# Cross-attention layers with mixture-of-experts, ternary and spline feed-forward blocks

A Trainium2 kernel in raw Bass, and a series of changes to it. Each change is traced through the code, then its result is given.

The kernel keeps the activations of four batches in `x` and runs eight layers in turn: attention at 0, 2, 4 and 6, and feed-forward blocks at 1, 3, 5 and 7. The vector engine normalises and adds residuals, GpSimd supplies `rstd`, the tensor engine transposes and multiplies into eight PSUM banks, and the scalar engine moves results out of PSUM and applies activation functions. The sync engine loads constants under grouped semaphores, streams expert weights through two-slot rings and stores the output from two slots of `o7`. Counting semaphores order the engines: most waits are for a running total built from the batch index and from tables such as `res_before` and `chunk_before`. Drains order dependent instructions within one engine.

## The inputs

The reference program's inputs, by name, type and shape:

~~~text
x: float32 [4, 512, 128]
ctx_1024: float32 [4, 32, 128]
mask_B_ik0: int32 [4]
mask_Bx1xSxS2_bk1: bool [4, 1, 512, 32]
L0_xattn_Wq: float32 [128, 512]
L0_xattn_Wk: float32 [128, 512]
L0_xattn_Wv: float32 [128, 512]
L0_xattn_Wo: float32 [512, 128]
L0_xattn_bo: float32 [128]
L0_ffn_gate_w: float32 [8, 128]
L0_ffn_gate_b: float32 [8]
L0_ffn_expert_bias: float32 [8]
L0_ffn_w1: float32 [8, 128, 512]
L0_ffn_b1: float32 [8, 512]
L0_ffn_w2: float32 [8, 512, 128]
L0_ffn_b2: float32 [8, 128]
L1_xattn_Wq: float32 [128, 128]
L1_xattn_Wk: float32 [128, 128]
L1_xattn_Wv: float32 [128, 128]
L1_xattn_Wo: float32 [128, 128]
L1_ffn_gate: float32 [128, 16]
L1_ffn_W1: float32 [16, 128, 256]
L1_ffn_b1: float32 [16, 256]
L1_ffn_W2: float32 [16, 256, 128]
L1_ffn_b2: float32 [16, 128]
L2_xattn_Wq: float32 [128, 128]
L2_xattn_bq: float32 [128]
L2_xattn_Wk: float32 [128, 128]
L2_xattn_bk: float32 [128]
L2_xattn_Wv: float32 [128, 128]
L2_xattn_bv: float32 [128]
L2_xattn_Wo: float32 [128, 128]
L2_xattn_bo: float32 [128]
L2_ffn_fast_b: float32 [16, 16]
L2_ffn_w_fc: float32 [512, 128]
L2_ffn_w_proj: float32 [128, 512]
L2_ffn_u: float32 [512, 16]
L2_ffn_v: float32 [16, 128]
L2_ffn_gate: float32 []
L3_xattn_Wq: float32 [128, 128]
L3_xattn_Wk: float32 [128, 128]
L3_xattn_Wv: float32 [128, 128]
L3_xattn_Wo: float32 [128, 128]
L3_ffn_signatures_raw: float32 [64, 128]
L3_ffn_knot_values: float32 [8]
L3_ffn_temperature: float32 [1]
L3_ffn_compress_w1: float32 [128, 32]
L3_ffn_compress_b1: float32 [32]
L3_ffn_compress_w2: float32 [32, 2]
L3_ffn_compress_b2: float32 [2]
L3_ffn_spline_w1: float32 [64, 2, 16]
L3_ffn_spline_b1: float32 [64, 16]
L3_ffn_spline_w2: float32 [64, 16, 1]
L3_ffn_spline_b2: float32 [64, 1]
L3_ffn_directions: float32 [64, 128]
L3_ffn_norm_gamma: float32 [128]
L3_ffn_norm_beta: float32 [128]
L3_ffn_output_scale: float32 [1]
~~~

## The kernel

This version passes the check below. Parts that the changes do not touch are left out, as marked.

~~~python
from contextlib import ExitStack
import concourse.bass as bass
from concourse import mybir
F32 = mybir.dt.float32
U8 = mybir.dt.uint8
ALU = mybir.AluOpType
ACT = mybir.ActivationFunctionType
AX_X = mybir.AxisListType.X
P = 128
B, S, D = 4, 512, 128
W = S // P
SK = 32
H0, DH0, KW = 8, 64, 8
H, DH = 16, 8
HC = 4
VC = HC * DH + HC
EPS = 1e-5
BIG = 3.0e38
MOE = {1: (8, 4), 3: (16, 2)}
NEG3 = -1.0e9 * DH ** 0.5
KNOTS = 8
CL, TPC = 8, 8
NT = CL * TPC
GRID = 16
TAB = 4 * GRID + 1 + D
COMP = 32
def build(nc, A, out):
    ctx = ExitStack()
    with ctx:
        def sb(name, cols, parts=P, dt=F32):
            return ctx.enter_context(nc.sbuf_tensor(name, [parts, cols], dt))
        def sem(name):
            return ctx.enter_context(nc.semaphore(name))
        x = sb("x", B * S)
        bank = [ctx.enter_context(nc.psum_tensor(f"bank{i}", [P, 512], F32)) for i in range(8)]
        xT_ps, q_ps, s_ps, e_ps, y_ps = bank[0], bank[1], bank[2:4], bank[4:6], bank[7]
        o_ps = [bank[6], bank[1]]
        ident = sb("ident", P)
        ones = sb("ones", P)
        onerow = sb("onerow", P, parts=1)
        mask16 = sb("mask16", H)
        mask4 = sb("mask4", HC)
        desc = sb("desc", 16)
        mhalf = sb("mhalf", W)
        stats = sb("stats", W * 6)
        mv = sb("mv", W * 2)
        veps = sb("veps", W)
        rstd = sb("rstd", W)
        xn = sb("xn", S)
        xnT = sb("xnT", S)
        ctxT = sb("ctxT", B * SK)
        peT = sb("peT", SK)
        hcT = sb("hcT", B * SK)
        ctxR = sb("ctxR", B * P)
        wk0, wv0 = sb("wk0", 512), sb("wv0", 512)
# ... lines 56 to 65 left out
        AL = (2, 4, 6)
# ... lines 67 to 165 left out
        s_y = sem("s_y")
        s_res = sem("s_res")
        s_s0, s_sub0, s_exp0, s_p0, s_pP0, s_pT0 = (sem(n) for n in (
            "s_s0", "s_sub0", "s_exp0", "s_p0", "s_pP0", "s_pT0"))
# ... lines 170 to 172 left out
        s_gate = sem("s_gate")
        s_gP = sem("s_gP")
        s_gT = sem("s_gT")
        s_all = sem("s_all")
        s_w = {l: [sem(f"s_w{l}_{i}") for i in range(2)] for l in MOE}
        s_h = sem("s_h")
        s_hr = sem("s_hr")
        s_my = sem("s_my")
        s_free = sem("s_free")
        s_h5, s_r5, s_q5 = sem("s_h5"), sem("s_r5"), sem("s_q5")
        s_sc, s_hc7, s_hg7, s_cp7, s_cb7, s_th7 = (sem(n) for n in (
            "s_sc", "s_hc7", "s_hg7", "s_cp7", "s_cb7", "s_th7"))
        s_sg, s_ex, s_oh, s_ohP, s_ohT, s_tb, s_o7 = (sem(n) for n in (
            "s_sg", "s_ex", "s_oh", "s_ohP", "s_ohT", "s_tb", "s_o7"))
        s_out = [sem(f"s_out{i}") for i in range(2)]
        def tile_of(buf, i, n=P):
            return buf[:, i * n:(i + 1) * n]
        def batch_of(b):
            return x[:, bass.ds(b * S, S)]
        res_before = {0: 0, 1: 4, 2: 8, 3: 12, 4: 16, 5: 20, 6: 24}
        att_before = {2: 0, 4: 4, 6: 8}
        moe_before = {1: 0, 3: 4}
        unit_before = {1: 0, 3: 8 * B}
        chunk_before = {1: 0, 3: 8 * B * 4}
        loads = {}
        block = ctx.enter_context(nc.Block())
        @block.sync
        def _(sp):
            def load(s, dst, src):
                sp.dma_start(dst, src).then_inc(s, 16)
                loads[s.name] = loads.get(s.name, 0) + 16
            def rows(src, n=P):
                return src.partition_broadcast(n)
# ... lines 206 to 245 left out
            load(s_c5, gate5[:, :], rows(A["gate5"]))
            load(s_c7, raw[:, :], A["rawT"])
            load(s_c7, cw1[:, :], A["L3_ffn_compress_w1"])
            load(s_c7, cb1[:, :], A["cb1"])
            load(s_c7, cw2[:, :], A["L3_ffn_compress_w2"])
            load(s_c7, cb2[:, :], rows(A["L3_ffn_compress_b2"]))
            load(s_c7, table[:, :], A["table"])
            load(s_c7, knots[:, :], rows(A["L3_ffn_knot_values"]))
            load(s_c7, temp[:, 0:1], rows(A["L3_ffn_temperature"]))
            load(s_c7, oscale[:, :], rows(A["L3_ffn_output_scale"]))
            load(s_c7, gamma[:, :], rows(A["L3_ffn_norm_gamma"]))
            load(s_c7, beta[:, :], rows(A["L3_ffn_norm_beta"]))
            for l in MOE:
                E, C = MOE[l]
                w1v = A[f"w1_{l}"].rearrange("e p f -> p e f")
                w2v = A[f"w2_{l}"].rearrange("e p f -> p e f")
                def expert(e, slot):
                    n = C * P
                    sp.dma_start(tile_of(ring1[l], slot, n), w1v[:, bass.ds(e, 1), :].rearrange("p e f -> p (e f)")).then_inc(s_w[l][slot], 16)
                    sp.dma_start(tile_of(ring2[l], slot, n), w2v[:, bass.ds(e, 1), :].rearrange("p e f -> p (e f)")).then_inc(s_w[l][slot], 16)
                expert(0, 0)
                expert(1, 1)
                with sp.Fori(1, E // 2) as i:
                    for slot in range(2):
                        sp.wait_ge(s_my, i * (2 * B) + (unit_before[l] + B * (slot - 1)))
                        expert(i * 2 + slot, slot)
            for b in range(B):
                sp.wait_ge(s_o7, b + 1)
                sp.dma_start(out[b].rearrange("(w p) f -> p w f", p=P),
                             tile_of(o7, b % 2, S).rearrange("p (w f) -> p w f", w=W)).then_inc(s_out[b % 2], 16)
            for i in range(2):
                sp.wait_ge(s_out[i], 32)
        @block.gpsimd
        def _(pool):
            nc.gpsimd.memset(mhalf[:, :], -0.5).then_inc(s_free, 2)
            nc.gpsimd.memset(onerow[:, :], 1.0).then_inc(s_set, 1)
            nc.gpsimd.memset(vZ[:, :], 0.0).then_inc(s_set, 1)
            nc.gpsimd.memset(neg3[:, :], NEG3).then_inc(s_set, 1)
            nc.gpsimd.memset(cap6[:, :], BIG).then_inc(s_set, 1)
            pool.wait_ge(s_set, 4)
            pool.wait_ge(s_free, 2)
            def power(n):
                pool.wait_ge(s_var, n + 1)
                nc.gpsimd.tensor_tensor(rstd[:, :], veps[:, :], mhalf[:, :], ALU.pow).then_inc(s_rstd, 1)
            def keep(n, b, l):
                pool.wait_ge(s_xnT, n + 1)
                nc.gpsimd.tensor_copy(xnT_all[:, bass.ds(b * S, S)], xnT[:, :]).then_inc(s_all, 1)
            power(0)
            with pool.Fori(0, B) as b:
                power(b + 1)
            for l in (1, 3):
                with pool.Fori(0, B - 1) as b:
                    keep(b + 4 * l, b, l)
                    power(b + (4 * l + 1))
                keep(4 * l + 3, 3, l)
                power(4 * l + 4)
                with pool.Fori(0, B) as b:
                    power(b + (4 * l + 5))
            with pool.Fori(0, 2 * B) as b:
                power(b + 21)
            with pool.Fori(0, B - 1) as b:
                power(b * 2 + 29)
                power(b * 2 + 30)
            power(35)
        @block.vector
        def _(dve):
            v = nc.vector
            def bn(src, var_n):
                for w in range(W):
                    v.bn_stats(stats[:, w * 6:w * 6 + 6], src(w))
                dve.drain()
                for w in range(W):
                    v.bn_aggr(mv[:, 2 * w:2 * w + 2], stats[:, w * 6:w * 6 + 6])
                dve.drain()
                v.tensor_scalar_add(veps[:, :], mv[:, 1:2 * W:2], EPS).then_inc(s_var, 1)
            def norm(n, b, var_n=None):
                var_n = n if var_n is None else var_n
                dve.drain()
                bn(lambda w: x[:, bass.ds(b * S + w * P, P)], var_n)
                dve.wait_ge(s_rstd, var_n + 1)
                if not (isinstance(n, int) and n == 0):
                    dve.wait_ge(s_xT, n)
                for w in range(W):
                    i = v.tensor_scalar(tile_of(xn, w), x[:, bass.ds(b * S + w * P, P)], mv[:, 2 * w:2 * w + 1],
                                        rstd[:, w:w + 1], ALU.subtract, ALU.mult)
                i.then_inc(s_xn, 1)
            def add_y(layer, b):
                k = res_before[layer]
                dve.wait_ge(s_y, b + (k + 1))
                v.tensor_tensor(batch_of(b), batch_of(b), y_ps[:, :], ALU.add).then_inc(s_res, 1)
            dve.wait_ge(s_c0, loads["s_c0"])
            v.tensor_tensor(hcT[:, :].rearrange("p (b j) -> p b j", b=B), ctxT[:, :].rearrange("p (b j) -> p b j", b=B),
                            peT[:, :].unsqueeze(1).to_broadcast([P, B, SK]), ALU.add)
            v.tensor_copy(ctxR[:, :].rearrange("p (b r j) -> p b r j", b=B, r=HC),
                          ctxT[:, :].rearrange("p (b j) -> p b j", b=B).unsqueeze(2).to_broadcast([P, B, HC, SK])).then_inc(s_hc, 1)
            dve.wait_ge(s_pp, 1)
            v.tensor_copy(kT0[:, :], bank[0][:, :]).then_inc(s_pv, 1)
# ... lines 343 to 356 left out
            for g in range(4):
                dve.wait_ge(s_pp, 5 + g)
                v.tensor_copy(VW0[:, g * 512:(g + 1) * 512], bank[4 + g][0:64, :]).then_inc(s_pv, 1)
            dve.wait_ge(s_ca, loads["s_ca"])
            v.copy_predicated(cap6[:, :], mask_u8[:, :], neg3[:, :])
            for i_l, l in enumerate(AL):
# ... lines 363 to 370 left out
                v.tensor_tensor(vb[:, :, 0:HC * DH].rearrange("p t (h d) -> p t h d", h=HC),
                                bank[1][:, :].rearrange("p (t h d) -> p t h d", h=HC, d=DH),
                                mask4[:, :].unsqueeze(1).unsqueeze(3).to_broadcast([P, B * 4, HC, DH]), ALU.mult)
                v.tensor_copy(vb[:, :, HC * DH:VC], mask4[:, :].unsqueeze(1).to_broadcast([P, B * 4, HC])).then_inc(s_pv, 1)
            dve.wait_ge(s_c5, loads["s_c5"])
            def ternary(wt, s0, parts):
                n = 512 // parts
# ... lines 378 to 401 left out
            v.scalar_tensor_tensor(wfcT[:, :], bank[3][:, :], gate5[:, 0:1], wfcT[:, :], ALU.mult, ALU.add).then_inc(s_pv, 1)
            dve.wait_ge(s_c7, loads["s_c7"])
            v.tensor_scalar(sgq[:, 0:NT], raw[:, :], 0.3, None, ALU.is_gt)
            v.tensor_scalar(sgq[:, NT:2 * NT], raw[:, :], -0.3, None, ALU.is_lt)
# ... lines 406 to 451 left out
            def scores(l, n, w):
                t = n * 4 + w
                sp_ = s_ps[w % 2][:, :].rearrange("p (h j) -> p h j", h=H)
                m = mx[:, (w % 2) * H:(w % 2 + 1) * H]
                dve.wait_ge(s_s, t + 1)
                return t, sp_, m
            def max_sub(l, k, b, w):
                t = (b + k) * W + w
                s = s_ps[w % 2][:, :].rearrange("p (h j) -> p h j", h=H)
                m = mx[:, (w % 2) * H:(w % 2 + 1) * H]
                dve.wait_ge(s_s, t + 1)
                if l == 4 and w == 0:
                    v.tensor_tensor(s[0:SK], s[0:SK], cap4[0:SK, :].unsqueeze(1).to_broadcast([SK, H, SK]), ALU.min)
                    dve.drain()
                if l == 6:
                    v.tensor_tensor(s, s, cap6[:, bass.ds((b * W + w) * SK, SK)].unsqueeze(1).to_broadcast([P, H, SK]), ALU.min)
                    dve.drain()
                v.tensor_reduce(m, s, AX_X, ALU.max)
                dve.drain()
                v.tensor_tensor(tile_of(e_sb, w % 2, 512).rearrange("p (h j) -> p h j", h=H), s,
                                m.unsqueeze(2).to_broadcast([P, H, SK]), ALU.subtract).then_inc(s_sub, 1)
            def normalise(l, k, b, w):
                t = (b + k) * W + w
                o = o_ps[w % 2][:, 0:4 * VC].rearrange("p (c v) -> p c v", c=4)
                r = rs[:, (w % 2) * H:(w % 2 + 1) * H].rearrange("p (c h) -> p c h", c=4)
                dve.wait_ge(s_o, t + 1)
                v.reciprocal(r, o[:, :, HC * DH:VC])
                dve.drain()
                v.tensor_tensor(tile_of(on, w).rearrange("p (c h d) -> p c h d", c=4, h=HC),
                                o[:, :, 0:HC * DH].rearrange("p c (h d) -> p c h d", h=HC),
                                r.unsqueeze(3).to_broadcast([P, 4, HC, DH]), ALU.mult).then_inc(s_on, 1)
            def attention(l, b):
                k = att_before[l]
                max_sub(l, k, b, 0)
                max_sub(l, k, b, 1)
                max_sub(l, k, b, 2)
                normalise(l, k, b, 0)
                max_sub(l, k, b, 3)
                normalise(l, k, b, 1)
                norm(b + (4 * l + 1), (b + 1) % B)
                normalise(l, k, b, 2)
                normalise(l, k, b, 3)
                add_y(l, b)
# ... lines 495 to 508 left out
            def gating(l, b, more):
                E, C = MOE[l]
                k = moe_before[l]
                w_ = [P, W, E]
                def three(buf):
                    return buf[:, 0:W * E].rearrange("p (w e) -> p w e", w=W)
                logit = q_ps[:, 0:W * E].rearrange("p (w e) -> p w e", w=W)
                gout = gates[l][:, bass.ds(b * (W * E), W * E)].rearrange("p (w e) -> p w e", w=W)
                dve.wait_ge(s_g, b + (k + 1))
                if l == 1:
                    v.tensor_tensor(three(gv), logit, gb[:, :].unsqueeze(1).to_broadcast(w_), ALU.add)
                    dve.drain()
                    v.tensor_tensor(three(gv), three(gv), eb[:, :].unsqueeze(1).to_broadcast(w_), ALU.add)
                    dve.drain()
                    first_largest(three(ge), three(gv), E, gred)
                    v.tensor_copy(gout, three(ge))
                    v.tensor_copy(three(gr), three(ge)).then_inc(s_gate, 1)
                else:
                    v.tensor_reduce(gred[:, 0:W], logit, AX_X, ALU.max)
                    dve.drain()
                    v.tensor_tensor(three(gv), logit, gred[:, 0:W].unsqueeze(2).to_broadcast(w_), ALU.subtract).then_inc(s_gsub, 1)
                    dve.wait_ge(s_gexp, b + 1)
                    v.tensor_reduce(gred[:, 0:W], three(gv), AX_X, ALU.add)
                    dve.drain()
                    v.reciprocal(gred[:, W:2 * W], gred[:, 0:W])
                    dve.drain()
                    v.tensor_tensor(three(gr), three(gv), gred[:, W:2 * W].unsqueeze(2).to_broadcast(w_), ALU.mult)
                    dve.drain()
                    v.tensor_copy(three(gv), three(gr))
                    dve.drain()
                    for k_ in range(3):
                        one = gsel if k_ == 0 else ge
                        first_largest(three(one), three(gv), E, gred)
                        if k_ < 2:
                            v.scalar_tensor_tensor(three(gv), three(one), -2.0, three(gv), ALU.mult, ALU.add)
                        if k_ > 0:
                            v.tensor_tensor(three(gsel), three(gsel), three(ge), ALU.add)
                        dve.drain()
                    v.tensor_tensor(three(gr), three(gr), three(gsel), ALU.mult)
                    dve.drain()
                    v.tensor_reduce(gred[:, 0:W], three(gr), AX_X, ALU.add)
                    dve.drain()
                    v.tensor_scalar(gred[:, W:2 * W], gred[:, 0:W], 1e-12, None, ALU.max)
                    dve.drain()
                    v.reciprocal(gred[:, 0:W], gred[:, W:2 * W])
                    dve.drain()
                    v.tensor_tensor(gout, three(gr), gred[:, 0:W].unsqueeze(2).to_broadcast(w_), ALU.mult)
                    v.tensor_tensor(three(ge), three(gr), gred[:, 0:W].unsqueeze(2).to_broadcast(w_), ALU.mult)
                    dve.drain()
                    v.tensor_copy(three(gr), three(ge)).then_inc(s_gate, 1)
                if more:
                    norm(b + (4 * l + 1), b + 1)
                add_y(l, b)
            def experts(l):
                E, C = MOE[l]
# ... lines 564 to 575 left out
            def moe(l):
                with dve.Fori(0, B - 1) as b:
                    gating(l, b, True)
                gating(l, B - 1, False)
                experts(l)
                norm(4 * l + 4, 0)
            dve.wait_ge(s_cm, loads["s_cm"])
            moe(1)
            with dve.Fori(0, B) as b:
# ... lines 585 to 588 left out
            with dve.Fori(0, B) as b:
                for c in range(4):
                    r = tile_of(r5, c % 2, S)
                    dve.wait_ge(s_r5, b * 4 + (c + 1))
                    v.tensor_tensor(tile_of(h_sb, c, S), r, r, ALU.mult).then_inc(s_q5, 1)
                with_b = (b + 1) % B
                norm(b + 21, with_b)
# ... lines 596 to 598 left out
            def c7_(i, n=CL):
                return c7[:, i * W * 8:(i + 1) * W * 8]
# ... lines 601 to 622 left out
            def splines(b, more):
                n_sc = CL + NT
                sc_ps = q_ps[:, 0:W * n_sc]
                dve.wait_ge(s_sc, b + 1)
                v.tensor_scalar(sc7[:, :], sc_ps, temp[:, 1:2], 88.0, ALU.mult, ALU.min).then_inc(s_sg, 1)
                dve.wait_ge(s_ex, b + 1)
                v.tensor_scalar(sc7[:, :], sc7[:, :], 1.0, None, ALU.add)
                dve.drain()
# ... lines 631 to 636 left out
                def four(i):
                    return c7_(i).rearrange("p (w n) -> p w n", w=W)
# ... lines 639 to 651 left out
                for w in range(W):
                    i = v.tensor_tensor(one7[:, w * NT:(w + 1) * NT].rearrange("p (c t) -> p c t", t=TPC),
                                        four(2)[:, w].unsqueeze(2).to_broadcast([P, CL, TPC]),
                                        four(3)[:, w].unsqueeze(1).to_broadcast([P, CL, TPC]), ALU.mult)
                i.then_inc(s_oh, 1)
                cp = comp7[:, 0:2 * W].rearrange("p (w i) -> p w i", w=W)
                dve.wait_ge(s_cp7, b + 1)
                v.tensor_tensor(cp, bank[3][:, 0:2 * W].rearrange("p (w i) -> p w i", w=W),
                                cb2[:, :].unsqueeze(1).to_broadcast([P, W, 2]), ALU.add).then_inc(s_cb7, 1)
                dve.wait_ge(s_th7, b + 1)
                dve.wait_ge(s_tb, b + 1)
                def row(w, a, n):
                    return bank[4 + w // 2][:, (w % 2) * TAB + a:(w % 2) * TAB + a + n]
                def g(w):
                    return g7[:, w * GRID:(w + 1) * GRID]
                def co(w, i):
                    return comp7[:, 2 * W + 2 * w + i:2 * W + 2 * w + i + 1]
# ... lines 669 to 691 left out
                    v.tensor_scalar(tile_of(y7, w), tile_of(y7, w), mv[:, 2 * w:2 * w + 1], rstd[:, w:w + 1], ALU.subtract, ALU.mult)
                dve.drain()
                if more:
                    norm(b + 29, b + 1, b * 2 + 30)
                wide = [P, W, D]
                def w3(a):
                    return a.rearrange("p (w f) -> p w f", w=W)
                v.tensor_tensor(w3(z7[:, :]), w3(y7[:, :]), gamma[:, :].unsqueeze(1).to_broadcast(wide), ALU.mult)
                dve.drain()
                v.tensor_tensor(w3(z7[:, :]), w3(z7[:, :]), beta[:, :].unsqueeze(1).to_broadcast(wide), ALU.add)
                dve.drain()
                if isinstance(b, int) and b >= 2:
                    dve.wait_ge(s_out[b % 2], 16)
                v.tensor_tensor(tile_of(o7, b % 2, S), z7[:, :], batch_of(b), ALU.add).then_inc(s_o7, 1)
            for b in range(B):
                splines(b, b < B - 1)
        @block.scalar
        def _(act):
            a = nc.scalar
            def copy_xT(n):
                act.wait_ge(s_xT, n + 1)
                a.copy(xnT[:, :], xT_ps[:, :]).then_inc(s_xnT, 1)
            act.wait_ge(s_ca, loads["s_ca"])
            for i, l in enumerate(AL):
                act.wait_ge(s_pp, 9 + 2 * i)
                if i:
                    act.wait_ge(s_pv, 8 + 2 * i - 1)
                if l == 4:
                    a.activation(kT[:, :], bank[0][:, 0:P], ACT.Identity, bias=bk[:, 0:1]).then_inc(s_pa, 1)
                else:
                    a.copy(kT[:, :], bank[0][:, 0:P]).then_inc(s_pa, 1)
            copy_xT(0)
            def windows(b):
                act.wait_ge(s_sub0, b + 1)
                a.activation(p0[:, :], p0[:, :], ACT.Exp, scale=DH0 ** -0.5).then_inc(s_exp0, 1)
                copy_xT(b + 1)
                act.wait_ge(s_pP0, b + 1)
                a.copy(pT0[:, :], e_ps[0][0:64, :]).then_inc(s_pT0, 1)
            with act.Fori(0, B) as b:
                windows(b)
            def attention(l, b):
                n = b + 4 * l
                k = att_before[l]
                scale = 1.0 if l == 2 else DH ** -0.5
                def exp(w):
                    act.wait_ge(s_sub, (b + k) * W + (w + 1))
                    e = tile_of(e_sb, w % 2, 512)
                    a.activation(e, e, ACT.Exp, scale=scale).then_inc(s_exp, 1)
                def copy(w):
                    act.wait_ge(s_e, (b + k) * W + (w + 1))
                    a.copy(tile_of(eT, w % 2, 512), e_ps[w % 2][:, :]).then_inc(s_eT, 1)
                act.wait_ge(s_q, b + (k + 1))
                if l == 4:
                    a.activation(qT[:, :], q_ps[:, :], ACT.Identity, bias=bq[:, 0:1]).then_inc(s_qT, 1)
                else:
                    a.copy(qT[:, :], q_ps[:, :]).then_inc(s_qT, 1)
                exp(0)
                exp(1)
                copy(0)
                exp(2)
                copy(1)
                exp(3)
                copy_xT(n + 1)
                copy(2)
                copy(3)
                act.wait_ge(s_oP, b + (k + 1))
                a.copy(oT[:, :], y_ps[:, :]).then_inc(s_oT, 1)
            def moe(l):
                E, C = MOE[l]
                k = moe_before[l]
                def gating(b, more):
                    if l == 3:
                        act.wait_ge(s_gsub, b + 1)
                        a.activation(gv[:, 0:W * E], gv[:, 0:W * E], ACT.Exp).then_inc(s_gexp, 1)
                    if more:
                        act.wait_ge(s_all, b + (k + 1))
                        copy_xT(b + (4 * l + 1))
                    act.wait_ge(s_gP, b + (k + 1))
                    a.copy(gT[0:E, :], e_ps[0][0:E, :]).then_inc(s_gT, 1)
                with act.Fori(0, B - 1) as b:
                    gating(b, True)
                gating(B - 1, False)
                with act.Fori(0, E) as e:
                    act.drain()
                    a.copy(b1e[:, 0:C], b1[l][:, bass.ds(e * C, C)])
                    act.drain()
                    for b in range(B):
                        for c in range(C):
                            i = e * (B * C) + (chunk_before[l] + b * C + c)
                            act.wait_ge(s_h, i + 1)
                            hb = bank[2 + (b * C + c) % 4]
                            a.activation(h_sb[:, ((b % 2) * 4 + c) * S:((b % 2) * 4 + c + 1) * S], hb[:, :], ACT.Relu,
                                         bias=b1e[:, c:c + 1]).then_inc(s_hr, 1)
                act.wait_ge(s_all, k + 4)
                copy_xT(4 * l + 4)
            def loop_attention(l):
                with act.Fori(0, B) as b:
                    attention(l, b)
            act.wait_ge(s_cm, loads["s_cm"])
            moe(1)
            loop_attention(2)
            moe(3)
            loop_attention(4)
            with act.Fori(0, B) as b:
                for c in range(4):
                    act.wait_ge(s_h5, b * 4 + (c + 1))
                    if c >= 2:
                        act.wait_ge(s_q5, b * 4 + (c - 1))
                    else:
                        act.wait_ge(s_q5, b * 4 + 0)
                    a.activation(tile_of(r5, c % 2, S), bank[2 + c][:, :], ACT.Relu).then_inc(s_r5, 1)
                copy_xT(b + 21)
            loop_attention(6)
            def splines(b, more):
                act.wait_ge(s_sg, b + 1)
                a.activation(sc7[:, :], sc7[:, :], ACT.Exp).then_inc(s_ex, 1)
                act.wait_ge(s_hc7, b + 1)
                a.activation(h7[:, :], bank[2][0:COMP, :], ACT.Gelu, bias=cb1[:, 0:1]).then_inc(s_hg7, 1)
                act.wait_ge(s_ohP, b + 1)
                a.copy(oneT7[:, :], bank[6][0:NT, :]).then_inc(s_ohT, 1)
                act.wait_ge(s_cb7, b + 1)
                a.activation(comp7[:, 2 * W:4 * W], comp7[:, 0:2 * W], ACT.Tanh).then_inc(s_th7, 1)
                if more:
                    copy_xT(b + 29)
            act.wait_ge(s_c7, loads["s_c7"])
            for b in range(B):
                splines(b, b < B - 1)
        @block.tensor
        def _(pe):
            mm = nc.tensor.matmul
            pe.wait_ge(s_c0, loads["s_c0"])
            pe.wait_ge(s_hc, 1)
            for c in range(4):
                i = mm(tile_of(bank[0], c), tile_of(wk0, c), hcT[:, :], start=True, stop=True)
            i.then_inc(s_pp, 1)
            for c in range(4):
                i = mm(tile_of(bank[1], c), tile_of(wv0, c), hcT[:, :], start=True, stop=True)
            i.then_inc(s_pp, 1)
            pe.wait_ge(s_pv, 1)
# ... lines 831 to 838 left out
            for t in range(B * W):
                for c in range(4):
                    i = mm(tile_of(bank[4 + t // 4], t % 4)[0:64], vz[:, c, t, :], tile_of(wo0, c), start=(c == 0), stop=(c == 3))
                if t % 4 == 3:
                    i.then_inc(s_pp, 1)
            pe.wait_ge(s_ca, loads["s_ca"])
            for n, l in enumerate(AL):
                if n:
                    pe.wait_ge(s_pa, n)
                mm(bank[0][:, 0:P], wk[l][:, :], ctxT[:, :], start=True, stop=True).then_inc(s_pp, 1)
                if n:
                    pe.wait_ge(s_pv, 8 + 2 * n)
# ... lines 851 to 854 left out
                i.then_inc(s_pp, 1)
            pe.wait_ge(s_c5, loads["s_c5"])
            for n in range(2):
                pe.wait_ge(s_pv, 15 + n)
                for c in range(4):
                    i = nc.tensor.transpose(tile_of(bank[n], c), tile_of(ab, c), ident[:, :])
                i.then_inc(s_pp, 1)
            mm(bank[2][0:16, 0:P], fbT[:, :], v5[:, :], start=True, stop=True).then_inc(s_pp, 1)
            pe.wait_ge(s_pv, 17)
            mm(bank[3][:, :], t1[:, :], u5T[:, :], start=True, stop=True).then_inc(s_pp, 1)
            pe.wait_ge(s_pv, 19)
            def transposes(n):
                pe.wait_ge(s_xn, n + 1)
                if not (isinstance(n, int) and n == 0):
                    pe.wait_ge(s_xnT, n)
                for w in range(W):
                    i = nc.tensor.transpose(tile_of(xT_ps, w), tile_of(xn, w), ident[:, :])
                i.then_inc(s_xT, 1)
            def bias_then(layer):
                if layer in bo_row:
                    mm(y_ps[:, :], onerow[0:1, :], bo_row[layer][0:1, :], start=True, stop=False, skip_group_check=True)
            def y_matmul(layer, w, lhsT, rhs, first=True, last=True):
                biased = layer in bo_row
                return mm(tile_of(y_ps, w), lhsT, rhs, start=(first and not biased), stop=last, skip_group_check=biased)
            transposes(0)
            def windows(b):
# ... lines 881 to 884 left out
                transposes(b + 1)
                pe.wait_ge(s_res, b)
                pe.wait_ge(s_p0, b + 1)
                bias_then(0)
                for w in range(W):
                    i = nc.tensor.transpose(e_ps[0][0:64, w * P:(w + 1) * P], p0[:, w * 64:(w + 1) * 64], ident[:, :])
                i.then_inc(s_pP0, 1)
                pe.wait_ge(s_pT0, b + 1)
# ... lines 893 to 897 left out
            def attention(l, b):
                n = b + 4 * l
                k = att_before[l]
                def s(w):
                    t = (b + k) * W + w
                    mm(s_ps[w % 2][:, :], tile_of(qT, w), kB[l][:, bass.ds(b * 512, 512)], start=True, stop=True).then_inc(s_s, 1)
                def e(w):
                    t = (b + k) * W + w
                    pe.wait_ge(s_exp, t + 1)
                    for c in range(4):
                        i = nc.tensor.transpose(tile_of(e_ps[w % 2], c), e_sb[:, (w % 2) * 512 + c * P:(w % 2) * 512 + (c + 1) * P], ident[:, :])
                    i.then_inc(s_e, 1)
                def o(w):
                    t = (b + k) * W + w
                    pe.wait_ge(s_eT, t + 1)
                    if w >= 2:
                        pe.wait_ge(s_on, t - 1)
                    for c in range(4):
                        i = mm(o_ps[w % 2][:, c * VC:(c + 1) * VC],
                               eT[:, (w % 2) * 512 + c * P:(w % 2) * 512 + (c + 1) * P],
                               vB[l][:, bass.ds((b * 4 + c) * VC, VC)], start=True, stop=True)
                    i.then_inc(s_o, 1)
                pe.wait_ge(s_xnT, n + 1)
                mm(q_ps[:, :], wq[l][:, :], xnT[:, :], start=True, stop=True).then_inc(s_q, 1)
                pe.wait_ge(s_qT, b + (k + 1))
                s(0)
                s(1)
                e(0)
                s(2)
                o(0)
                e(1)
                s(3)
                o(1)
                transposes(n + 1)
                e(2)
                o(2)
                e(3)
                o(3)
                pe.wait_ge(s_on, (b + k + 1) * W)
                pe.wait_ge(s_res, b + res_before[l])
                for w in range(W):
                    i = nc.tensor.transpose(tile_of(y_ps, w), tile_of(on, w), ident[:, :])
                i.then_inc(s_oP, 1)
                pe.wait_ge(s_oT, b + (k + 1))
                bias_then(l)
                for w in range(W):
                    i = y_matmul(l, w, tile_of(oT, w), wo[l][:, :])
                i.then_inc(s_y, 1)
            def moe(l):
                E, C = MOE[l]
                k = moe_before[l]
                def gating(b, more):
                    n = b + 4 * l
                    pe.wait_ge(s_xnT, n + 1)
                    for w in range(W):
                        i = mm(q_ps[:, w * E:(w + 1) * E], tile_of(xnT, w), gw[l][:, :], start=True, stop=True)
                    i.then_inc(s_g, 1)
                    if more:
                        transposes(n + 1)
                    pe.wait_ge(s_gate, b + (k + 1))
                    for w in range(W):
                        i = nc.tensor.transpose(e_ps[0][0:E, w * P:(w + 1) * P], gr[:, w * E:(w + 1) * E], ident[:, :])
                    i.then_inc(s_gP, 1)
                    pe.wait_ge(s_gT, b + (k + 1))
                    pe.wait_ge(s_res, b + res_before[l])
                    for w in range(W):
                        i = mm(tile_of(y_ps, w), gT[0:E, w * P:(w + 1) * P], b2[l][:, :], start=True, stop=True)
                    i.then_inc(s_y, 1)
# ... lines 966 to 968 left out
                pe.wait_ge(s_all, k + 4)
                pe.wait_ge(s_res, res_before[l] + 4)
                def hidden(e, b, slot, skip_first):
                    for c in range(C):
                        i = e * (B * C) + (chunk_before[l] + b * C + c)
                        if not skip_first:
                            pe.wait_ge(s_hr, i - 3)
                        mm(bank[2 + (b * C + c) % 4][:, :], ring1[l][:, (slot * C + c) * P:(slot * C + c + 1) * P],
                           tile_of(xnT_all, b, S), start=True, stop=True).then_inc(s_h, 1)
                def second(e, b, slot):
                    u = e * B + (unit_before[l] + b)
                    pe.wait_ge(s_hr, e * (B * C) + (chunk_before[l] + (b + 1) * C))
                    pe.wait_ge(s_free, u + 1)
                    for w in range(W):
                        for c in range(C):
                            h0 = ((b % 2) * 4 + c) * S + w * P
                            i = mm(tile_of(bank[6 + b % 2], w), h_sb[:, h0:h0 + P],
                                   ring2[l][:, (slot * C + c) * P:(slot * C + c + 1) * P], start=(c == 0), stop=(c == C - 1))
                    i.then_inc(s_my, 1)
# ... lines 988 to 1001 left out
                if l == 1:
                    for c in range(C):
                        mm(bank[2 + c][:, :], ring1[l][:, c * P:(c + 1) * P], tile_of(xnT_all, 0, S), start=True, stop=True).then_inc(s_h, 1)
                else:
                    hidden(0, 0, 0, False)
                with pe.Fori(0, E // 2 - 1) as i:
                    pair(i, False)
                pair(E // 2 - 1, True)
                transposes(4 * l + 4)
            def loop_attention(l):
                with pe.Fori(0, B) as b:
                    attention(l, b)
            pe.wait_ge(s_cm, loads["s_cm"])
            moe(1)
            loop_attention(2)
            moe(3)
            loop_attention(4)
            with pe.Fori(0, B) as b:
                pe.wait_ge(s_xnT, b + 21)
                for c in range(4):
                    mm(bank[2 + c][:, :], tile_of(wfcT, c), xnT[:, :], start=True, stop=True).then_inc(s_h5, 1)
                pe.wait_ge(s_res, b + res_before[5])
                pe.wait_ge(s_q5, b * 4 + 4)
                for w in range(W):
                    for c in range(4):
                        i = mm(tile_of(y_ps, w), h_sb[:, c * S + w * P:c * S + (w + 1) * P], tile_of(wpjT, c), start=(c == 0), stop=(c == 3))
                i.then_inc(s_y, 1)
                transposes(b + 21)
            loop_attention(6)
            def splines(b, more):
                pe.wait_ge(s_xnT, b + 29)
                n = CL + NT
                if b:
                    pe.wait_ge(s_o7, b)
                for w in range(W):
                    i = mm(q_ps[:, w * n:(w + 1) * n], tile_of(xnT, w), rhs7[:, :], start=True, stop=True)
                i.then_inc(s_sc, 1)
                mm(bank[2][0:COMP, :], cw1[:, :], xnT[:, :], start=True, stop=True).then_inc(s_hc7, 1)
                pe.wait_ge(s_hg7, b + 1)
                for w in range(W):
                    i = mm(bank[3][:, 2 * w:2 * w + 2], h7[:, w * P:(w + 1) * P], cw2[:, :], start=True, stop=True)
                i.then_inc(s_cp7, 1)
                pe.wait_ge(s_oh, b + 1)
                for w in range(W):
                    i = nc.tensor.transpose(bank[6][0:NT, w * P:(w + 1) * P], one7[:, w * NT:(w + 1) * NT], ident[:, :])
                i.then_inc(s_ohP, 1)
                pe.wait_ge(s_ohT, b + 1)
                for w in range(W):
                    i = mm(bank[4 + w // 2][:, (w % 2) * TAB:(w % 2 + 1) * TAB], oneT7[:, w * P:(w + 1) * P], table[:, :], start=True, stop=True)
                i.then_inc(s_tb, 1)
                if more:
                    transposes(b + 29)
            pe.wait_ge(s_c7, loads["s_c7"])
            for b in range(B):
                splines(b, b < B - 1)
def constants(np):
    f = np.float32
    rows = np.arange(P)
    pos = np.arange(SK, dtype=f)[:, None]
    denom = np.power(f(10000.0), f(2.0) * np.arange(D // 2, dtype=f) / f(D))
    ang = pos / denom
    pe = np.zeros((SK, D), f)
    pe[:, 0::2] = np.sin(ang)
    pe[:, 1::2] = np.cos(ang)
    q, k = np.arange(P)[:, None], np.arange(SK)[None, :]
    return {
        "ident": np.eye(P, dtype=f),
        "peT": np.ascontiguousarray(pe.T),
        "mask16": (rows[:, None] // DH == np.arange(H)[None, :]).astype(f),
        "mask4": (rows[:, None] // SK == np.arange(HC)[None, :]).astype(f),
        "desc": np.tile(np.arange(16, 0, -1).astype(f), (P, 1)),
        "cap4": np.where(k > q, f(-BIG), f(BIG)).astype(f),
    }
def kernel(**inputs):
    import numpy as np
    import concourse.bacc as bacc
    from concourse.bass_utils import run_bass_kernel_spmd
    I = {k: np.asarray(v) for k, v in inputs.items()}
    def lay(a):
        return np.ascontiguousarray(a)
    def by_chunk(w):
        return lay(w.reshape(-1, P, w.shape[1]).transpose(1, 0, 2).reshape(P, -1))
    A = constants(np)
    for name in ("x", "L0_xattn_Wk", "L0_xattn_Wv", "L0_ffn_gate_b", "L0_ffn_expert_bias", "L0_ffn_b2", "L1_ffn_b2",
                 "L1_ffn_gate", "L2_ffn_w_fc", "L2_ffn_w_proj", "L2_ffn_v", "L3_ffn_compress_w1", "L3_ffn_compress_w2",
                 "L3_ffn_compress_b2", "L3_ffn_knot_values", "L3_ffn_temperature", "L3_ffn_output_scale",
                 "L3_ffn_norm_gamma", "L3_ffn_norm_beta"):
        A[name] = lay(I[name])
    A["ctxT"] = lay(I["ctx_1024"].reshape(B * SK, D).T)
    A["wq0T"] = by_chunk(I["L0_xattn_Wq"].T)
    A["wo0"] = by_chunk(I["L0_xattn_Wo"])
    A["bo0"] = lay(np.tile(I["L0_xattn_bo"], W)[None])
    for l, name, flip in ((2, "L1", False), (4, "L2", True), (6, "L3", True)):
        for w in "qkvo":
            a = I[f"{name}_xattn_W{w}"]
            A[f"w{w}{l}"] = lay(a.T if flip else a)
    A["bq"] = lay(I["L2_xattn_bq"][:, None])
    A["bk"] = lay(I["L2_xattn_bk"][:, None])
    A["bv"] = lay(I["L2_xattn_bv"][None])
    A["bo4"] = lay(np.tile(I["L2_xattn_bo"], W)[None])
    A["mask"] = lay(I["mask_Bx1xSxS2_bk1"]).reshape(B * S, SK)
    A["gw1"] = lay(I["L0_ffn_gate_w"].T)
    for l, name in ((1, "L0_ffn_"), (3, "L1_ffn_")):
        E, C = MOE[l]
        u = "w" if l == 1 else "W"
        A[f"b1_{l}"] = lay(I[name + "b1"].reshape(E, C, P).transpose(2, 0, 1).reshape(P, E * C))
        A[f"w1_{l}"] = lay(I[name + u + "1"])
        A[f"w2_{l}"] = lay(I[name + u + "2"].reshape(E, C, P, D).transpose(0, 2, 1, 3).reshape(E, P, C * D))
    A["fbT"] = lay(I["L2_ffn_fast_b"].T)
    A["uT"] = lay(I["L2_ffn_u"].T)
    A["gate5"] = lay(I["L2_ffn_gate"].reshape(1))
    A["rawT"] = lay(I["L3_ffn_signatures_raw"].T)
    A["cb1"] = lay(I["L3_ffn_compress_b1"][:, None])
    A["table"] = lay(np.concatenate([I["L3_ffn_spline_w1"].reshape(NT, 2 * GRID), I["L3_ffn_spline_b1"],
                                     I["L3_ffn_spline_w2"].reshape(NT, GRID), I["L3_ffn_spline_b2"],
                                     I["L3_ffn_directions"]], axis=1))
    nc = bacc.Bacc("TRN2", target_bir_lowering=False, num_devices=1)
    handles = {k: nc.dram_tensor(f"in_{k}", a.shape, mybir.dt.from_np(a.dtype), kind="ExternalInput").ap() for k, a in A.items()}
    out = nc.dram_tensor("out_0", (B, S, D), F32, kind="ExternalOutput").ap()
# ... lines 1121 to 1124 left out
~~~

## The check

Each version is built for the chip and then run in the instruction-level simulator with its race detector on. The run must end, and the outputs must be finite and agree with the reference within bounds. A version can fail by a data race (a PSUM bank conflict among them), a semaphore race, a deadlock, NaN or inf, wrong values, a read of memory that it has not written, or a refusal by the build. The simulator fills memory that was never written with NaN and refuses most reads of bytes that still belong to an earlier tile.

## Change 1, to the kernel above

~~~diff
--- before.py
+++ after.py
@@ -182,9 +182,8 @@
         s_h5, s_r5, s_q5 = sem("s_h5"), sem("s_r5"), sem("s_q5")
         s_sc, s_hc7, s_hg7, s_cp7, s_cb7, s_th7 = (sem(n) for n in (
             "s_sc", "s_hc7", "s_hg7", "s_cp7", "s_cb7", "s_th7"))
-        s_sg, s_ex, s_oh, s_ohP, s_ohT, s_tb, s_o7 = (sem(n) for n in (
-            "s_sg", "s_ex", "s_oh", "s_ohP", "s_ohT", "s_tb", "s_o7"))
-        s_out = [sem(f"s_out{i}") for i in range(2)]
+        s_sg, s_ex, s_oh, s_ohP, s_ohT, s_tb, s_o7, s_out = (sem(n) for n in (
+            "s_sg", "s_ex", "s_oh", "s_ohP", "s_ohT", "s_tb", "s_o7", "s_out"))
         def tile_of(buf, i, n=P):
             return buf[:, i * n:(i + 1) * n]
         def batch_of(b):
@@ -272,9 +271,8 @@
             for b in range(B):
                 sp.wait_ge(s_o7, b + 1)
                 sp.dma_start(out[b].rearrange("(w p) f -> p w f", p=P),
-                             tile_of(o7, b % 2, S).rearrange("p (w f) -> p w f", w=W)).then_inc(s_out[b % 2], 16)
-            for i in range(2):
-                sp.wait_ge(s_out[i], 32)
+                             tile_of(o7, b % 2, S).rearrange("p (w f) -> p w f", w=W)).then_inc(s_out, 16)
+            sp.wait_ge(s_out, 16 * B)
         @block.gpsimd
         def _(pool):
             nc.gpsimd.memset(mhalf[:, :], -0.5).then_inc(s_free, 2)
@@ -701,7 +699,7 @@
                 v.tensor_tensor(w3(z7[:, :]), w3(z7[:, :]), beta[:, :].unsqueeze(1).to_broadcast(wide), ALU.add)
                 dve.drain()
                 if isinstance(b, int) and b >= 2:
-                    dve.wait_ge(s_out[b % 2], 16)
+                    dve.wait_ge(s_out, 16 * (b - 1))
                 v.tensor_tensor(tile_of(o7, b % 2, S), z7[:, :], batch_of(b), ALU.add).then_inc(s_o7, 1)
             for b in range(B):
                 splines(b, b < B - 1)
@@ -1099,7 +1097,7 @@
     A["bk"] = lay(I["L2_xattn_bk"][:, None])
     A["bv"] = lay(I["L2_xattn_bv"][None])
     A["bo4"] = lay(np.tile(I["L2_xattn_bo"], W)[None])
-    A["mask"] = lay(I["mask_Bx1xSxS2_bk1"]).reshape(B * S, SK)
+    A["mask"] = lay(I["mask_Bx1xSxS2_bk1"]).reshape(B * S, SK).view(np.uint8)
     A["gw1"] = lay(I["L0_ffn_gate_w"].T)
     for l, name in ((1, "L0_ffn_"), (3, "L1_ffn_")):
         E, C = MOE[l]
~~~

The change replaces the two `s_out` semaphores with one shared by all output stores, adjusts its waits, and views `A["mask"]` as `np.uint8`. Two things are to be checked: whether `s_out` at `16 * (b - 1)` means that the store reading slot `b % 2` of `o7` has finished, and whether the viewed `A["mask"]` keeps the shape and dtype that the load into `mask_u8` needs.

The store loop's wait is `sp.wait_ge(s_o7, b + 1)`, so store 1 is issued as soon as the vector engine has finished batch 1, whether or not store 0 has landed. When the vector engine reaches batch 2, `s_o7` stands at 2 and stores 0 and 1 can both be in flight. Both now raise `s_out`.

A store's 16 is made of increments from DMA engines that finish independently. `dve.wait_ge(s_out, 16 * (b - 1))` asks for 16 at batch 2, and 16 can be reached by store 0 alone or with increments of store 1 in place of some of store 0's. The value does not say that store 0 has finished reading slot 0, yet the next instruction overwrites `tile_of(o7, b % 2, S)`, slot 0. Batch 3 has the same flaw: 32 can include increments of store 2.

`load` issues on the sync queue, and a DMA from there cannot cast, so the array bound for `mask_u8` already has one byte per element. The `np.uint8` view keeps its shape, 2048 by 32.

Verdict: it fails with a semaphore race.

Result: the version failed with a semaphore race.

~~~text
SemaphoreRace: DVE (I-2310) waits for semaphore $169 s_out >= 16, which can be met by SP (I-179) (incremented it to 16) and also by SP (I-181) (incremented it to 32): on hardware the wait may pass after either.
~~~

## Change 2, to the kernel above

~~~diff
--- before.py
+++ after.py
@@ -1011,7 +1011,6 @@
             def loop_attention(l):
                 with pe.Fori(0, B) as b:
                     attention(l, b)
-            pe.wait_ge(s_cm, loads["s_cm"])
             moe(1)
             loop_attention(2)
             moe(3)
@@ -1051,7 +1050,6 @@
                 i.then_inc(s_tb, 1)
                 if more:
                     transposes(b + 29)
-            pe.wait_ge(s_c7, loads["s_c7"])
             for b in range(B):
                 splines(b, b < B - 1)
 def constants(np):
@@ -1099,7 +1097,7 @@
     A["bk"] = lay(I["L2_xattn_bk"][:, None])
     A["bv"] = lay(I["L2_xattn_bv"][None])
     A["bo4"] = lay(np.tile(I["L2_xattn_bo"], W)[None])
-    A["mask"] = lay(I["mask_Bx1xSxS2_bk1"]).reshape(B * S, SK)
+    A["mask"] = lay(I["mask_Bx1xSxS2_bk1"]).reshape(B * S, SK).view(np.uint8)
     A["gw1"] = lay(I["L0_ffn_gate_w"].T)
     for l, name in ((1, "L0_ffn_"), (3, "L1_ffn_")):
         E, C = MOE[l]
~~~

The change removes the tensor engine's waits on `s_cm` and `s_c7`, and views `A["mask"]` as `np.uint8`. Two things are to be checked: whether the waits that remain order the tensor engine's reads in `moe(1)` after the loads counted by `s_cm`, and whether those ahead of `splines` order its reads of `cw1`, `cw2` and `table` after the loads counted by `s_c7`.

In `moe(1)` the tensor engine reads `gw[l]` first. Ahead of `transposes(0)` it passes `pe.wait_ge(s_c5, loads["s_c5"])`, the full count. That count includes `load(s_c5, gate5[:, :], rows(A["gate5"]))`. From there to the end of the sync block `load` names only `s_c7`, so the `s_cm` loads were issued earlier on the same queue. Both sides of the `gate5` load have 128 as slowest dimension, so it uses all 16 DMA engines. The Trainium skill (DMA: Bandwidth & Descriptors) states that an engine's increment lands only after every earlier write from that engine. The full `s_c5` count therefore means that the `s_cm` data is in SBUF.

The vector engine passes `dve.wait_ge(s_c7, loads["s_c7"])` before its own `moe(1)`, where `gating` raises `s_gate`. The tensor engine's `gating(0)` waits `pe.wait_ge(s_gate, b + (k + 1))`, that is 1, and `splines` follows in its program. Its reads of `cw1`, `cw2` and `table` are thus after the `s_c7` loads.

Loads on the sync queue cannot cast, so the mask already has one-byte elements and the view keeps its shape.

Verdict: it passes the check.

Result: the version passed the check.

## Change 3, to the kernel above

~~~diff
--- before.py
+++ after.py
@@ -284,6 +284,7 @@
             nc.gpsimd.memset(cap6[:, :], BIG).then_inc(s_set, 1)
             pool.wait_ge(s_set, 4)
             pool.wait_ge(s_free, 2)
+            pool.wait_ge(s_res, 1)
             def power(n):
                 pool.wait_ge(s_var, n + 1)
                 nc.gpsimd.tensor_tensor(rstd[:, :], veps[:, :], mhalf[:, :], ALU.pow).then_inc(s_rstd, 1)
~~~

The change adds a GpSimd wait for `s_res` to reach 1, after the setup memsets and before the first `power`. Two things are to be checked: whether the first increment of `s_res` can happen without any `s_rstd` increment from `power`, and whether the memset results that other engines need are signalled through `s_set` and `s_free` ahead of the new wait.

`s_res` is raised by `add_y`, which first runs `dve.wait_ge(s_y, b + (k + 1))` and so needs `s_y` at 1 or more. The tensor engine raises `s_y` only after `transposes(0)` in its program, and `transposes(0)` starts with `pe.wait_ge(s_xn, n + 1)`, that is 1. `s_xn` is raised by `norm`, which before that runs `dve.wait_ge(s_rstd, var_n + 1)`, so `s_rstd` must be at least 1. `s_rstd` is raised by `power`.

`power(0)` now stands behind `pool.wait_ge(s_res, 1)`. The circle is closed: GpSimd waits with `s_res` at 0, the vector engine waits in `norm` with `s_rstd` at 0, the tensor engine waits with `s_xn` at 0, and `s_y` stays 0, so `add_y` cannot supply the first increment. None of them can move.

The memsets are in order. `mhalf` raises `s_free` by 2 and the other four bring `s_set` to 4, all issued ahead of the new wait, and GpSimd's waits for 4 and 2 pass. That releases the setup but adds nothing to `s_res`, so the run cannot end.

Verdict: it deadlocks.

Result: the version deadlocked.

~~~text
DeadlockException: Deadlock detected!
simulate(): machine quiescent with 18 timeline(s) still parked — deadlock:
  Core 0: PL waits for DVE, DVE waits for PL.
  The program has branches, so an instruction said to be still to come may never run.
  Core 0: PL is stuck at I-198 (EventSemaphore, just before kernel.py:290): s_res (Sem131) is 0 and must be >= 1. DVE I-532 (TensorTensor, kernel.py:336) would add 1, but comes 38 instructions a
~~~

## Change 4, to the kernel above

~~~diff
--- before.py
+++ after.py
@@ -797,8 +797,6 @@
                     act.wait_ge(s_h5, b * 4 + (c + 1))
                     if c >= 2:
                         act.wait_ge(s_q5, b * 4 + (c - 1))
-                    else:
-                        act.wait_ge(s_q5, b * 4 + 0)
                     a.activation(tile_of(r5, c % 2, S), bank[2 + c][:, :], ACT.Relu).then_inc(s_r5, 1)
                 copy_xT(b + 21)
             loop_attention(6)
~~~

The change removes the scalar engine's `s_q5` wait ahead of the `r5` writes for chunks 0 and 1 of each batch. Two things are to be checked: whether other waits order those writes after the vector engine's reads of the same `r5` slots in the previous batch, and whether the kept `s_q5` wait orders chunks 2 and 3 after the reads of chunks 0 and 1.

For chunks 0 and 1 of batch `b`, the scalar engine writes slots 0 and 1 of `r5`, which the vector engine last read for chunks 2 and 3 of batch `b - 1`. Those reads bring `s_q5` to 4`b`. The write is still behind `act.wait_ge(s_h5, b * 4 + (c + 1))`, and the tensor engine raises that count with batch `b`'s matmuls into `bank[2 + c]`. In the iteration before, it passed `pe.wait_ge(s_q5, b * 4 + 4)`, which for batch `b - 1` is 4`b`. So `s_h5` reaching the awaited count means that `s_q5` is already 4`b`. At `b` = 0 the deleted wait was for 0 and ordered nothing.

The kept wait is `act.wait_ge(s_q5, b * 4 + (c - 1))`. Chunk 2 reuses slot 0 and asks for 4`b` + 1, the increment of the vector engine's multiply of chunk 0. Chunk 3 reuses slot 1 and asks for 4`b` + 2, the multiply of chunk 1. The increment is attached to the `tensor_tensor` that reads `r`, so it comes once that read is complete, and each slot is free when it is written.

Verdict: it passes the check.

Result: the version passed the check.
